# A change to a kernel

A Trainium2 kernel in raw Bass. Each change is traced through the code before it is run; then its result is given, and at the end why.

## The inputs

From the reference program:

~~~python
kernel_name = 'mk_seq_postln_d1_jaxref_r8_fe7d10'
~~~

The reference program's inputs, by name, type and shape:

~~~text
L0_attn_x: float32 [2, 1024, 128]
L0_attn_W_in: float32 [128, 512]
L0_attn_conv_w: float32 [256, 1, 4]
L0_attn_conv_b: float32 [256]
L0_attn_W_x: float32 [256, 32]
L0_attn_W_dt: float32 [256, 256]
L0_attn_b_dt: float32 [256]
L0_attn_A_log: float32 [16]
L0_attn_D: float32 [256]
L0_attn_W_out: float32 [256, 128]
L0_ffn_w_g: float32 [128, 8]
L0_ffn_c_fc: float32 [8, 128, 512]
L0_ffn_c_proj: float32 [8, 512, 128]
~~~

## The kernel

This version passes the check below. Parts that the changes do not touch are left out, as marked.

~~~python
from contextlib import ExitStack
import numpy as np
import concourse.bass as bass
from concourse import mybir
from concourse.alu_op_type import AluOpType as ALU
F32 = mybir.dt.float32
BF16 = mybir.dt.bfloat16
U32 = mybir.dt.uint32
ACT = mybir.ActivationFunctionType
AX = mybir.AxisListType
P = 128
BATCH, SEQ, D_MODEL = 2, 1024, 128
D_INNER, D_STATE, D_CONV = 256, 16, 4
TOKENS = BATCH * SEQ
DT = D_INNER // P
CH = 512
NCH = SEQ // CH
NQ = TOKENS // CH
TILES = TOKENS // P
TPC = CH // P
PAD = D_CONV - 1
N_EXP, TOP_K, D_HID = 8, 2, 512
# ... lines 23 to 35 left out
HALF = CAPACITY // 2
ROW_SETS = 4
RUNS = TOP_K * TILES
EPS = 1e-05
GROUPS = NQ
WIDE = D_MODEL + N_EXP
LAST = NQ * D_STATE - 1
# ... lines 43 to 48 stand in the diff
    def up(self, k=1):
        self.n += k
        return self.n
def layer_program(nc, x, W_in, channel_values, conv_rows, W_x, W_dt, A_log, W_out, w_g, c_fc, c_proj, out):
    with ExitStack() as ctx:
        def sb(name, shape, dt=F32):
            return ctx.enter_context(nc.sbuf_tensor(name, shape, dt))
        def sem(name):
            return ctx.enter_context(nc.semaphore(name))
# ... lines 58 to 60 left out
        w_in_sb = sb("w_in_sb", [P, 2 * D_INNER])
# ... lines 62 to 64 left out
        conv_w_sb = channel_sb[:, :, 0:D_CONV]
        conv_b_sb, b_dt_sb, d_sb = (channel_sb[:, :, D_CONV + k] for k in range(3))
        a_log_sb = sb("a_log_sb", [P, D_STATE])
        a_exp = sb("a_exp", [P, D_STATE])
        a_neg = sb("a_neg", [P, D_STATE])
        w_x_sb = sb("w_x_sb", [P, DT, 2 * D_STATE])
        w_x4 = sb("w_x4", [P, DT, 4, 2 * D_STATE])
        w_dt_sb = sb("w_dt_sb", [P, DT, D_INNER])
        w_out_sb = sb("w_out_sb", [P, DT, D_MODEL])
        w_out_t = sb("w_out_t", [P, DT, P])
        w_cat = sb("w_cat", [P, DT, WIDE])
        center = sb("center", [P, WIDE])
        w_g_sb = sb("w_g_sb", [P, N_EXP])
        ident = sb("ident", [P, P])
        diag_d = sb("diag_d", [P, DT, P])
        pick = sb("pick", [P, 2 * D_STATE], BF16)
        selector = sb("selector", [P, D_STATE, P], BF16)
# ... lines 82 to 85 left out
        KEEP_AT, OFFSET_AT = N_EXP, N_EXP + TOP_K * N_EXP * (1 + TPC)
        route_values = sb("route_values", [P, OFFSET_AT + TOP_K * TPC])
        def route_parts(values):
            return (values[:, 0:N_EXP], values[:, KEEP_AT:OFFSET_AT],
                    values[:, OFFSET_AT:OFFSET_AT + TOP_K * TPC].rearrange("p (k j) -> p k j", k=TOP_K))
        blank = sb("blank", [P, SLOTS // P // CLEARS, ROW])
# ... lines 92 to 98 stand in the diff
        u = sb("u", [P, DT, TOKENS])
        dt = sb("dt", [P, 2, DT, CH])
        dtu = sb("dtu", [P, 2, DT, CH])
        bc_sb = sb("bc_sb", [P, CH])
        bc_parts = sb("bc_parts", [P, TOKENS], BF16)
# ... lines 104 to 106 left out
        soft = sb("soft", [P, DT, CH])
        drive = sb("drive", [P, 2, DT, CH])
        state = sb("state", [P, RING, DT, CH])
# ... lines 110 to 157 left out
        psum = ctx.enter_context(nc.psum_tensor("psum", [P, 8, CH], F32))
        Y_BANK, B_BANK, A_BANK = 0, 2, 4
        W_BANKS = [6, 7, B_BANK]
# ... lines 161 to 165 left out
        RANKS_AT, RANKS = 2 * WIDE, (TOP_K + 1) * N_EXP * TPC
# ... lines 167 to 172 left out
        def x_of(q, k=PAD):
            b, c = divmod(q, NCH)
            return x_chan[:, b, c * CH + k:(c + 1) * CH + k]
# ... lines 176 to 181 stand in the diff
        conv_rows_loaded = sem("conv_rows_loaded")
        w_conv_made = sem("w_conv_made")
        w_mid_loaded = sem("w_mid_loaded")
# ... lines 185 to 200 stand in the diff
        soft_ready = sem("soft_ready")
# ... lines 202 to 204 left out
        w_taken = [sem(f"w_taken{i}") for i in range(3)]
        first_bc_taken = sem("first_bc_taken")
        bc_split = sem("bc_split")
        pick_made = sem("pick_made")
        w_x4_ready = sem("w_x4_ready")
        selector_ready = sem("selector_ready")
# ... lines 211 to 226 stand in the diff
        last_product_ready = sem("last_product_ready")
# ... lines 228 to 272 left out
        block = ctx.enter_context(nc.Block())
# ... lines 274 to 298 stand in the diff
                 {n: [n - 2] for n in range(4, D_STATE)} | LATE, {n: [n - 2] for n in range(9, D_STATE)} | LATER][q] for q in range(NQ)]
        @block.sync
        def _(sp):
# ... lines 302 to 308 stand in the diff
            blank_results = result_rows.rearrange("(g p r) d -> g p (r d)", g=CLEARS, p=P)
            def clear(g):
                sp.dma_start(blank_slots[g], blank[:, :, :].rearrange("p r d -> p (r d)")).then_inc(rows_cleared, 16)
                sp.dma_start(blank_results[g], zeros[:, :]).then_inc(rows_cleared, 16)
# ... lines 313 to 379 left out
        def _(pe):
            pe.wait_ge(ident_made, 2)
            def turn_x(q):
                pe.wait_ge(x_loaded[q], 16)
                if q >= 2:
                    pe.wait_ge(x_chan_ready[q - 2], 1)
# ... lines 386 to 397 stand in the diff
                b, c = divmod(q, NCH)
                for j in range(2):
                    t = PAD + c * CH + (2 * half + j) * P
                    last = nc.tensor.matmul(psum[:, bank, j * D_INNER:(j + 1) * D_INNER], x_chan[:, b, t:t + P], w_in_sb[:, D_INNER:],
                                            start=True, stop=True)
                return last
            def project_bc(q, bank):
                pe.wait_ge(u_ready, DT * (q + 1))
                for k in range(DT):
                    last = nc.tensor.matmul(psum[:, bank, :], w_x4[:, k, :, :].rearrange("p a b -> p (a b)"),
                                            u[:, k, q * CH:(q + 1) * CH], start=(k == 0), stop=(k == DT - 1))
                return last
            def project_dt(q, r, bank):
                for k in range(DT):
# ... lines 412 to 444 stand in the diff
                        nc.tensor.matmul(psum[:, Y_BANK + d, :], diag_d[:, d, :], u[:, d, q * CH:(q + 1) * CH],
# ... lines 446 to 475 left out
            def add_last():
                i = LAST % PRODUCTS
                for d in (1, 0):
# ... lines 479 to 482 left out
                    nc.tensor.matmul(psum[:, Y_BANK + d, :], ident[:, :], product[:, i, d, :],
                                     start=False, stop=True, skip_group_check=True).then_inc(summed, 1)
            def job_bank(name):
# ... lines 486 to 491 stand in the diff
                project_bc(q, bank).then_inc(made, 1)
            def dt_job(q, r):
                bank, made = job_bank(f"dt{q}{'ab'[r]}")
                project_dt(q, r, bank).then_inc(made, 1)
            def conv_job(q, d, taps):
                bank, made = job_bank(f"conv{q}{'ab'[d]}")
                for k in taps:
                    last = nc.tensor.matmul(psum[:, bank, :], w_conv[:, k, d * P:(d + 1) * P], x_of(q, k),
                                            start=(k == 0), stop=(k == D_CONV - 1))
                if D_CONV - 1 in taps:
                    last.then_inc(made, 1)
# ... lines 503 to 518 stand in the diff
                for j in range(2 * pair, 2 * pair + 2):
                    for k in range(DT):
                        nc.tensor.matmul(out_tile(q, j), y_chan[:, k, j * P:(j + 1) * P], w_cat[:, k, :], start=(k == 0), stop=False)
                    t = PAD + c * CH + j * P
                    last = nc.tensor.matmul(out_tile(q, j), x_chan[:, b, t:t + P], center[:, :], start=False, stop=True)
# ... lines 524 to 541 left out
            def count_choices(q):
                bank, made = job_bank(f"rank{q}")
                pe.wait_ge(chosen_ready, q + 1)
                at = ranks_psum(q)
# ... lines 546 to 548 left out
                nc.tensor.matmul(at[:, 1], minus_ones[:, :], marks_sum[:, 1, :, 0:TPC], start=False, stop=True)
                nc.tensor.matmul(at[:, 2], upto[:, :], marks[:, 1, :, 1:], start=True, stop=False)
# ... lines 551 to 602 stand in the diff
                        conv_job(3, 0, range(2 * (n - 9), 2 * (n - 8)))
                    if n == RANK[q]:
# ... lines 605 to 610 stand in the diff
# ... lines 611 to 674 left out
# ... lines 675 to 680 stand in the diff
            act.dma_start(w_dt_sb[:, :, :], W_dt.rearrange("(t p) m -> p t m", p=P)).then_inc(w_mid_loaded, 16)
# ... lines 682 to 721 stand in the diff
                return nc.scalar.activation(dt[:, q % 2, d, :], rows, ACT.Relu, bias=b_dt_sb[:, d:d + 1])
            act.wait_ge(act_step, step.up())
# ... lines 724 to 744 stand in the diff
                q, n = divmod(U, D_STATE)
                if q % NCH == 0:
                    act.wait_ge(scanned, DT * (U + 1))
                    nc.scalar.activation(carry[:, n, :], state[:, U % RING, :, CH - 1], ACT.Copy).then_inc(carried, 1)
            def job_made(name):
                bank, before = JOB[name]
                act.wait_ge(w_made[bank], before + 1)
                return psum[:, W_BANKS[bank], :], w_taken[bank]
# ... lines 753 to 759 left out
            def take_dt_job(q, d):
                rows, taken = job_made(f"dt{q}{'ab'[d]}")
                if d == 0:
# ... lines 763 to 769 stand in the diff
                act.wait_ge(act_step, step.n)
                nc.scalar.activation(soft[:, :, :], soft[:, :, :], ACT.Exp, scale=-1.0).then_inc(act_step, 1)
# ... lines 772 to 775 left out
            def take_conv(q, d):
                rows, taken = job_made(f"conv{q}{'ab'[d]}")
                nc.scalar.activation(u[:, d, q * CH:(q + 1) * CH], rows, ACT.Identity, bias=conv_b_sb[:, d:d + 1]).then_inc(taken, 1)
            def take_z(q, half):
                rows, taken = job_made(f"z{q}{'ab'[half]}")
                to = z_last[:, half, :] if q == NQ - 1 else z_tok[:, TPC * q + 2 * half:TPC * q + 2 * half + 2, :].rearrange("p j m -> p (j m)")
                nc.scalar.activation(to, rows, ACT.Copy).then_inc(taken, 1)
# ... lines 783 to 785 left out
            def silu_u(q):
                for d in "ab":
                    job_taken(f"conv{q}{d}")
                part = u[:, :, q * CH:(q + 1) * CH]
                nc.scalar.activation(part, part, ACT.Silu).then_inc(u_ready, DT)
            def silu_z(q):
                for half in "ab":
# ... lines 793 to 802 stand in the diff
                tiles = slice(TPC * q + 2 * pair, TPC * q + 2 * pair + 2)
                nc.scalar.activation(x1[:, tiles, :], rows[:, 0:2 * WIDE].rearrange("p (j m) -> p j m", m=WIDE)[:, :, 0:D_MODEL],
                                     ACT.Copy).then_inc(taken, 1)
# ... lines 806 to 830 left out
            def copy_sent(q):
                act.wait_ge(x1_ready, TPC * (q + 1))
                tiles = slice(TPC * q, TPC * (q + 1))
                nc.scalar.activation(sent[:, 1, tiles, 0:D_MODEL], sent[:, 0, tiles, 0:D_MODEL], ACT.Copy).then_inc(sent_copied, 1)
# ... lines 835 to 875 stand in the diff
                        carry_marks(q)
                    if n == SORT[q]:
# ... lines 878 to 884 left out
                    if n == EXPS[q]:
                        exponents(q - 1)
# ... lines 887 to 897 stand in the diff
# ... lines 898 to 932 left out
        def _(gp):
# ... lines 934 to 938 left out
            nc.gpsimd.memset(pick[:, :], 0.0).then_inc(gp_step, 1)
            for base in (0, 64, 96):
# ... lines 941 to 946 stand in the diff
            for d in range(DT):
# ... lines 948 to 954 stand in the diff
            gp.wait_ge(gp_step, step.up())
# ... lines 956 to 1006 left out
            def chain(ins):
                ins.then_inc(gp_step, 1)
                gp.wait_ge(gp_step, step.up())
# ... lines 1010 to 1049 left out
                                      oob_is_err=False).then_inc(seconds_sent if k else firsts_sent, 16)
# ... lines 1051 to 1067 stand in the diff
                        score(q - 1)
                    if n == ADD[q]:
# ... lines 1070 to 1072 left out
                    if q == 1 and n == PLACE[q]:
                        gp.wait_ge(rows_cleared, 16 * 2 * CLEARS)
# ... lines 1075 to 1082 stand in the diff
                for i in range(2):
# ... lines 1084 to 1093 left out
            for g in range(GROUPS):
                tiles = slice(TPC * g, TPC * (g + 1))
                gp.wait_ge(results_loaded[0][g], 16)
                nc.gpsimd.tensor_tensor(final[:, tiles, :], x1[:, tiles, :], results[:, tiles, :], ALU.add).then_inc(first_added, 1)
# ... lines 1098 to 1104 stand in the diff
                dve.wait_ge(dve_step, step.up())
# ... lines 1106 to 1137 stand in the diff
                    dve.wait_ge(dtu_ready, DT * (q + 1))
                dve.wait_ge(b_spread, U + 1)
                if U >= 2:
                    dve.wait_ge(scanned, DT * (U - 1))
                nc.vector.tensor_tensor(drive[:, U % 2, :, :], dtu[:, q % 2, :, :],
# ... lines 1143 to 1149 stand in the diff
                    reused = U - RING
                    if (reused // D_STATE) % NCH == 0:
                        dve.wait_ge(carried, reused // (NCH * D_STATE) * D_STATE + reused % D_STATE + 1)
                before = 0.0
# ... lines 1154 to 1160 stand in the diff
                dve.wait_ge(summed, DT * D_STATE * (q + 1))
                part = z_tok[:, TPC * q:TPC * (q + 1), :].rearrange("p j m -> p (j m)")
                nc.vector.tensor_tensor(part, part, psum[:, Y_BANK:Y_BANK + 2, :].rearrange("p a b -> p (a b)"), ALU.mult).then_inc(gated, 2)
# ... lines 1164 to 1266 left out
            def place_weights(q):
                bank, _ = JOB[f"rank{q}"]
                tiles = slice(TPC * q, TPC * (q + 1))
# ... lines 1270 to 1277 stand in the diff
            drives(0)
            for U in range(LAST + 1):
# ... lines 1280 to 1402 left out
~~~

## The check

Each version is built for the chip and then run in the instruction-level simulator with its race detector on. The run must end, and the outputs must be finite and agree with the reference within bounds. A version can fail by a data race, a semaphore race, a deadlock, NaN or inf, wrong values, a read of memory that it has not written, or a refusal by the build. The simulator fills memory that was never written with NaN and refuses most reads of bytes that still belong to an earlier tile.

## Change 1, to the kernel above

~~~diff
--- before.py
+++ after.py
@@ -43,6 +43,10 @@
 RING = 3
 PRODUCTS = 4
 C_SLOTS, C_PAIR = 4, 2
+PAUSES = (30, 60)
+FAR = tuple(U + 2 for U in PAUSES)
+def near(U):
+    return U - sum(m < U for m in FAR)
 class Tally:
     def __init__(self):
         self.n = 0
@@ -92,7 +96,6 @@
         zeros = sb("zeros", [P, RESULTS // P // CLEARS * D_MODEL])
         x_tok = sb("x_tok", [P, TILES, D_MODEL])
         x_chan = sb("x_chan", [P, BATCH, PAD + SEQ])
-        x_in = sb("x_in", [P, DT, PAD + NCH * CH])
         z_tok = sb("z_tok", [P, TILES - TPC, D_INNER])
         z_last = sb("z_last", [P, DT, CH])
         y_chan = sb("y_chan", [P, DT, CH])
@@ -176,6 +179,7 @@
         ident_made = sem("ident_made")
         consts_made = sem("consts_made")
         pads_made = sem("pads_made")
+        w_in_x_loaded = sem("w_in_x_loaded")
         x_loaded = [sem(f"x_loaded{q}") for q in range(NQ)]
         w_in_loaded = sem("w_in_loaded")
         vectors_loaded = sem("vectors_loaded")
@@ -185,16 +189,16 @@
         w_late_loaded = sem("w_late_loaded")
         x_turned = sem("x_turned")
         x_chan_ready = [sem(f"x_chan_ready{q}") for q in range(NQ)]
-        in_projected = [sem(f"in_projected{q}") for q in range(NCH)]
-        z_projected = [sem(f"z_projected{q}") for q in range(NCH)]
-        x_in_ready = sem("x_in_ready")
+        in_projected = sem("in_projected")
+        z_projected = sem("z_projected")
         z_ready = sem("z_ready")
         conv_done = sem("conv_done")
         u_ready = sem("u_ready")
         bc_projected = sem("bc_projected")
         dt_projected = sem("dt_projected")
         bc_rows_ready = sem("bc_rows_ready")
-        first_parts_ready = sem("first_parts_ready")
+        first_abs = sem("first_abs")
+        first_relu = sem("first_relu")
         c_stored = sem("c_stored")
         c_loaded = [sem(f"c_loaded{i}") for i in range(C_SLOTS)]
         bc_taken = sem("bc_taken")
@@ -211,16 +215,14 @@
         a_ready = sem("a_ready")
         diag_ready = sem("diag_ready")
         center_made = sem("center_made")
-        w_out_turned = sem("w_out_turned")
         w_out_t_ready = sem("w_out_t_ready")
-        w_cat_made = sem("w_cat_made")
-        w_cat_ready = sem("w_cat_ready")
         dve_step = sem("dve_step")
         act_step = sem("act_step")
         gp_step = sem("gp_step")
         b_spread = sem("b_spread")
         drive_ready = sem("drive_ready")
         decay_ready = sem("decay_ready")
+        far_decay_ready = sem("far_decay_ready")
         scanned = sem("scanned")
         carried = sem("carried")
         product_ready = sem("product_ready")
@@ -274,25 +276,27 @@
         x_rows = x.rearrange("b (j p) d -> p (b j) d", p=P)
         out_rows = out.rearrange("b (j p) d -> p (b j) d", p=P)
         LAST_BANKS = [[0, 1, 6, 7, 2], [3, 4, 5, 0, 1]]
-        JOBS = [("bc1", 0), ("dt1a", 1), ("dt1b", 0), ("conv2a", 1), ("conv2b", 0), ("z2a", 1), ("z2b", 0), ("z3a", 1), ("z3b", 0),
+        JOBS = [("conv1a", 0), ("conv1b", 1), ("z1a", 0), ("z1b", 1), ("bc1", 0), ("dt1a", 1), ("dt1b", 0), ("conv2a", 1), ("conv2b", 0),
+                ("z2a", 1), ("z2b", 0), ("wout", 1), ("wcat", 0),
                 ("bc2", 1), ("dt2a", 0), ("dt2b", 1), ("y0a", 0), ("y0b", 1), ("out0a", 0), ("out0b", 1), ("conv3a", 0), ("rank0", 1),
                 ("conv3b", 0),
                 ("bc3", 1), ("dt3a", 0), ("dt3b", 1), ("y1a", 0), ("y1b", 1), ("out1a", 0), ("out1b", 1), ("rank1", 1),
-                ("y2a", 0), ("y2b", 1), ("out2a", 0), ("out2b", 1), ("rank2", 1),
+                ("y2a", 0), ("y2b", 1), ("out2a", 0), ("out2b", 1), ("z3a", 0), ("rank2", 1), ("z3b", 0),
                 ("out3a", 0), ("out3b", 1), ("rank3", 2)]
+        BEHIND_FAR = {"bc3": FAR[0], "dt3a": FAR[0], "out3a": FAR[1], "out3b": FAR[1]}
         JOB = {name: (bank, sum(b == bank for _, b in JOBS[:k])) for k, (name, bank) in enumerate(JOBS)}
         GATE = [0, 2, 2, 2]
-        TURN = [0, 4, 4, 3]
-        OUT = [0, 6, 6, 5]
-        SORT = [0, 8, 8, 7]
-        MARK = [0, 9, 9, 8]
-        SQUARE = [0, 9, 9, 8]
-        RANK = [0, 10, 10, 9]
-        SCORE = [0, 10, 10, 9]
-        EXPS = [0, 11, 11, 10]
-        ADD = [0, 11, 11, 10]
-        SHARE = [0, 12, 12, 11]
-        PLACE = [0, 13, 13, 12]
+        TURN = [None, (4, 4), (4, 5), (3, 3)]
+        OUT = [0, 6, 7, 5]
+        SORT = [0, 8, 9, 7]
+        MARK = [0, 9, 10, 8]
+        SQUARE = [0, 9, 10, 8]
+        RANK = [0, 10, 11, 9]
+        SCORE = [0, 10, 11, 9]
+        EXPS = [0, 11, 12, 10]
+        ADD = [0, 11, 12, 10]
+        SHARE = [0, 12, 13, 11]
+        PLACE = [0, 13, 14, 12]
         LATE = {3: [0, 1]}
         LATER = {3: [], 4: [0], 5: [1], 6: [2], 7: [3, 4], 8: [5, 6]}
         SUMS = [[{n: [n - 2] for n in range(2, D_STATE)}, {n: [n - 2] for n in range(4, D_STATE)} | LATE,
@@ -302,7 +306,7 @@
             for q in range(NQ):
                 sp.dma_start(x_tok[:, TPC * q:TPC * (q + 1), :], x_rows[:, TPC * q:TPC * (q + 1), :]).then_inc(x_loaded[q], 16)
                 if q == 0:
-                    sp.dma_start(w_in_sb[:, :], W_in).then_inc(w_in_loaded, 16)
+                    sp.dma_start(w_in_sb[:, D_INNER:], W_in[:, D_INNER:]).then_inc(w_in_loaded, 16)
             sp.dma_start(w_out_sb[:, :, :], W_out.rearrange("(t p) m -> p t m", p=P)).then_inc(w_late_loaded, 16)
             sp.dma_start(w_g_sb[:, :], w_g).then_inc(w_late_loaded, 16)
             blank_slots = slot_rows.rearrange("(g p r) d -> g p (r d)", g=CLEARS, p=P)
@@ -386,12 +390,11 @@
                 for j in range(TPC):
                     last = nc.tensor.transpose(psum[:, W_BANKS[q % 2], j * P:(j + 1) * P], x_tok[:, TPC * q + j, :], ident[:, :])
                 last.then_inc(x_turned, 1)
-            X_BANKS, Z_BANKS = [Y_BANK, A_BANK], [B_BANK, Y_BANK]
-            def project_x(q):
-                pe.wait_ge(x_chan_ready[q], 1)
+            Z_BANK, BC_BANK = B_BANK, B_BANK + 1
+            def project_x():
+                pe.wait_ge(x_chan_ready[0], 1)
                 for d in range(DT):
-                    nc.tensor.matmul(psum[:, X_BANKS[q] + d, :], w_in_sb[:, d * P:(d + 1) * P], x_of(q),
-                                     start=True, stop=True).then_inc(in_projected[q], 1)
+                    nc.tensor.matmul(psum[:, Y_BANK + d, :], w_in_sb[:, d * P:(d + 1) * P], x_of(0), start=True, stop=True).then_inc(in_projected, 1)
             def project_z(q, half, bank):
                 if q == NQ - 1:
                     return nc.tensor.matmul(psum[:, bank, :], w_in_sb[:, (DT + half) * P:(DT + half + 1) * P], x_of(q), start=True, stop=True)
@@ -412,33 +415,33 @@
                     last = nc.tensor.matmul(psum[:, bank, :], w_dt_sb[:, k, r * P:(r + 1) * P],
                                             u[:, k, q * CH:(q + 1) * CH], start=(k == 0), stop=(k == DT - 1))
                 return last
-            for _ in range(10):
-                nc.tensor.transpose(psum[:, Y_BANK, 0:P], ident[:, :], ident[:, :])
+            for _ in range(5):
+                nc.tensor.matmul(psum[:, Y_BANK, 0:P], ident[:, :], ident[:, :], start=True, stop=True)
             turn_x(0)
+            pe.wait_ge(w_in_x_loaded, 16)
+            project_x()
             pe.wait_ge(w_in_loaded, 16)
-            project_x(0)
+            for half in range(2):
+                project_z(0, half, Z_BANK + half).then_inc(z_projected, 1)
             turn_x(1)
-            for d in range(DT):
-                project_z(0, d, Z_BANKS[0] + d).then_inc(z_projected[0], 1)
-            project_x(1)
-            turn_x(2)
-            pe.wait_ge(x_in_ready, DT)
-            for d in range(DT):
-                project_z(1, d, Z_BANKS[1] + d).then_inc(z_projected[1], 1)
+            pe.wait_ge(w_x4_ready, 1)
+            for k in range(DT):
+                pe.wait_ge(u_ready, k + 1)
+                if k == 0:
+                    pe.wait_ge(z_ready, DT)
+                part = u[:, k, 0:CH]
+                for r in range(DT):
+                    last = nc.tensor.matmul(psum[:, A_BANK + r, :], w_dt_sb[:, k, r * P:(r + 1) * P], part, start=(k == 0), stop=(k == DT - 1))
+                    if k:
+                        last.then_inc(dt_projected, 1)
+                    if r == 0:
+                        last = nc.tensor.matmul(psum[:, BC_BANK, :], w_x4[:, k, :, :].rearrange("p a b -> p (a b)"), part,
+                                                start=(k == 0), stop=(k == DT - 1))
+                        if k:
+                            last.then_inc(bc_projected, 1)
+                if k == 0:
+                    turn_x(2)
             turn_x(3)
-            pe.wait_ge(w_x4_ready, 1)
-            pe.wait_ge(x_chan_ready[2], 1)
-            project_bc(0, W_BANKS[0]).then_inc(bc_projected, 1)
-            pe.wait_ge(x_in_ready, DT * NCH)
-            for r in range(DT):
-                project_dt(0, r, A_BANK + r).then_inc(dt_projected, 1)
-            pe.wait_ge(w_late_loaded, 32)
-            pe.wait_ge(center_made, 1)
-            pe.wait_ge(x_chan_ready[NQ - 1], 1)
-            for k in range(DT):
-                nc.tensor.transpose(psum[:, W_BANKS[1], k * P:(k + 1) * P], w_out_sb[:, k, :], ident[:, :])
-            nc.tensor.matmul(psum[:, W_BANKS[1], DT * P:DT * P + N_EXP], center[:, 0:D_MODEL], w_g_sb[:, :],
-                             start=True, stop=True).then_inc(w_out_turned, 1)
             def start_y(q):
                 for d in range(DT):
                     if q == NQ - 1:
@@ -486,6 +489,8 @@
                 bank, before = JOB[name]
                 if before:
                     pe.wait_ge(w_taken[bank], before)
+                if name in BEHIND_FAR:
+                    pe.wait_ge(scanned, DT * (BEHIND_FAR[name] + 1))
                 return W_BANKS[bank], w_made[bank]
             def bc_job(q):
                 bank, made = job_bank(f"bc{q}")
@@ -503,16 +508,32 @@
             def z_job(q, half):
                 bank, made = job_bank(f"z{q}{'ab'[half]}")
                 project_z(q, half, bank).then_inc(made, 1)
-            def turn_y(q):
+            def turn_w_out():
+                bank, made = job_bank("wout")
+                pe.wait_ge(w_late_loaded, 32)
+                pe.wait_ge(center_made, 1)
+                for k in range(DT):
+                    nc.tensor.transpose(psum[:, bank, k * P:(k + 1) * P], w_out_sb[:, k, :], ident[:, :])
+                nc.tensor.matmul(psum[:, bank, DT * P:DT * P + N_EXP], center[:, 0:D_MODEL], w_g_sb[:, :], start=True, stop=True).then_inc(made, 1)
+            def center_w_out():
+                bank, made = job_bank("wcat")
+                pe.wait_ge(w_out_t_ready, 1)
+                pe.wait_ge(w_taken[JOB["wout"][0]], JOB["wout"][1] + 1)
+                for k in range(DT):
+                    last = nc.tensor.matmul(psum[:, bank, k * WIDE:(k + 1) * WIDE], w_out_t[:, k, :], center[:, :], start=True, stop=True)
+                last.then_inc(made, 1)
+            def turn_y(q, d):
                 pe.wait_ge(gated, 2 * (q + 1))
-                for d in range(DT):
-                    bank, made = job_bank(f"y{q}{'ab'[d]}")
-                    for j in range(TPC):
-                        last = nc.tensor.transpose(psum[:, bank, j * P:(j + 1) * P], z_tok[:, TPC * q + j, d * P:(d + 1) * P], ident[:, :])
-                    last.then_inc(made, 1)
+                bank, made = job_bank(f"y{q}{'ab'[d]}")
+                for j in range(TPC):
+                    last = nc.tensor.transpose(psum[:, bank, j * P:(j + 1) * P], z_tok[:, TPC * q + j, d * P:(d + 1) * P], ident[:, :])
+                last.then_inc(made, 1)
             def project_out(q, pair):
                 for d in "ab":
                     turned, before = JOB[f"y{q}{d}"]
+                    pe.wait_ge(w_taken[turned], before + 1)
+                if q == 0:
+                    turned, before = JOB["wcat"]
                     pe.wait_ge(w_taken[turned], before + 1)
                 bank, made = job_bank(f"out{q}{'ab'[pair]}")
                 b, c = divmod(q, NCH)
@@ -551,52 +572,55 @@
                 nc.tensor.matmul(at[:, 2], ones[:, :], marks_sum[:, 1, :, 0:TPC], start=False, stop=False)
                 nc.tensor.matmul(at[:, 2], ones[:, :], marks_sum[:, 0, :, TPC:TPC + 1].to_broadcast([P, N_EXP, TPC]),
                                  start=False, stop=True).then_inc(made, 1)
-            pe.wait_ge(w_out_t_ready, 2)
-            for k in range(DT):
-                last = nc.tensor.matmul(psum[:, W_BANKS[1], k * WIDE:(k + 1) * WIDE], w_out_t[:, k, :], center[:, :], start=True, stop=True)
-            last.then_inc(w_cat_made, 1)
+            pe.wait_ge(x_chan_ready[2], 1)
+            pe.wait_ge(w_conv_made, 1)
+            conv_job(1, 0, range(D_CONV))
             pe.wait_ge(selector_ready, 1)
             pe.wait_ge(first_bc_taken, 1)
-            pe.wait_ge(z_ready, DT * NCH)
             spread_b(0)
             spread_b(1)
             pe.wait_ge(diag_ready, DT)
             start_y(0)
-            pe.wait_ge(w_cat_ready, 1)
+            pe.wait_ge(x_chan_ready[3], 1)
             for U in range(LAST + 1):
                 q, n = divmod(U, D_STATE)
                 if 2 <= U + 1 <= LAST:
                     spread_b(U + 1)
                 if q and n < 2:
                     add_to_y(U - 2)
-                if q == NQ - 1 and n == TURN[q]:
-                    turn_y(q - 1)
+                if q == NQ - 1 and n == TURN[q][0]:
+                    for d in range(DT):
+                        turn_y(q - 1, d)
                 if q and n == 3:
                     pe.wait_ge(gated, 2 * q)
                     start_y(q)
                 for k in SUMS[q].get(n, []):
                     add_to_y(q * D_STATE + k)
                 if q == 0:
-                    if n == 0:
+                    if n <= 1:
+                        conv_job(1, 1, range(2 * n, 2 * n + 2))
+                    elif n <= 3:
+                        z_job(1, n - 2)
+                    elif n == 4:
                         bc_job(1)
-                    elif n <= 2:
-                        dt_job(1, n - 1)
                     elif n <= 6:
-                        pe.wait_ge(w_conv_made, 1)
-                        conv_job(2, 0, [n - 3])
+                        dt_job(1, n - 5)
                     elif n <= 10:
-                        conv_job(2, 1, [n - 7])
+                        conv_job(2, (n - 7) // 2, range((n - 7) % 2 * 2, (n - 7) % 2 * 2 + 2))
                     elif n <= 12:
                         z_job(2, n - 11)
-                    elif n <= 14:
-                        z_job(3, n - 13)
+                    elif n == 13:
+                        turn_w_out()
+                    elif n == 15:
+                        center_w_out()
                 else:
-                    if n == 0 and q < NQ - 1:
+                    if n == q - 1 and q < NQ - 1:
                         bc_job(q + 1)
-                    elif n in (1, 2) and q < NQ - 1:
-                        dt_job(q + 1, n - 1)
-                    if n == TURN[q] and q < NQ - 1:
-                        turn_y(q - 1)
+                    elif n in (q, q + 1) and q < NQ - 1:
+                        dt_job(q + 1, n - q)
+                    for d in range(DT):
+                        if n == TURN[q][d] and q < NQ - 1:
+                            turn_y(q - 1, d)
                     if n in (OUT[q], OUT[q] + 1):
                         project_out(q - 1, n - OUT[q])
                     if q == 1 and n in (9, 10):
@@ -605,6 +629,8 @@
                         count_choices(q - 1)
                     if q == 1 and n in (12, 13):
                         conv_job(3, 1, range(2 * (n - 12), 2 * (n - 11)))
+                    if q == NQ - 1 and n in (9, 11):
+                        z_job(3, (n - 9) // 2)
             project_last_x()
             add_to_y(LAST - 1)
             add_last()
@@ -675,6 +701,7 @@
         @block.scalar
         def _(act):
             step = Tally()
+            act.dma_start(w_in_sb[:, 0:D_INNER], W_in[:, 0:D_INNER]).then_inc(w_in_x_loaded, 16)
             act.dma_start(channel_sb[:, :, :], channel_values).then_inc(vectors_loaded, 16)
             act.dma_start(a_log_sb[:, :], A_log.partition_broadcast(P)).then_inc(vectors_loaded, 16)
             act.dma_start(w_x_sb[:, :, :], W_x.rearrange("(t p) m -> p t m", p=P)).then_inc(w_mid_loaded, 16)
@@ -682,40 +709,23 @@
             act.dma_start(conv_rows_sb[:, :, :].rearrange("p k d -> p (k d)"),
                           conv_rows.rearrange("k d -> (k d)").partition_broadcast(P)).then_inc(conv_rows_loaded, 16)
             act.preload_act_table(ACT.Silu)
-            act.wait_ge(pick_made, 1)
-            nc.scalar.activation(selector[:, :, :], pick[:, 0:D_STATE].unsqueeze(2).to_broadcast([P, D_STATE, P]),
-                                 ACT.Copy).then_inc(selector_ready, 1)
-            def copy_x_in(q):
-                for d in range(DT):
-                    act.wait_ge(in_projected[q], d + 1)
-                    nc.scalar.activation(x_in[:, d, PAD + q * CH:PAD + (q + 1) * CH], psum[:, [Y_BANK, A_BANK][q] + d, :],
-                                         ACT.Copy).then_inc(x_in_ready, 1)
-            def activate_z(q):
-                act.wait_ge(z_projected[q], DT)
-                bank = [B_BANK, Y_BANK][q]
-                nc.scalar.activation(z_tok[:, TPC * q:TPC * (q + 1), :].rearrange("p j m -> p (j m)"),
-                                     psum[:, bank:bank + DT, :].rearrange("p a b -> p (a b)"), ACT.Silu).then_inc(z_ready, DT)
-            def activate_u(q):
-                for d in range(DT):
-                    act.wait_ge(conv_done, DT * q + d + 1)
-                    part = u[:, d, q * CH:(q + 1) * CH]
-                    nc.scalar.activation(part, part, ACT.Silu).then_inc(u_ready, 1)
+            def activate_z():
+                act.wait_ge(z_projected, DT)
+                nc.scalar.activation(z_tok[:, 0:TPC, :].rearrange("p j m -> p (j m)"),
+                                     psum[:, B_BANK:B_BANK + DT, :].rearrange("p a b -> p (a b)"), ACT.Silu).then_inc(z_ready, DT)
+            def activate_u(d):
+                act.wait_ge(conv_done, d + 1)
+                nc.scalar.activation(u[:, d, 0:CH], u[:, d, 0:CH], ACT.Silu).then_inc(u_ready, 1)
             def copy_x(q):
                 act.wait_ge(x_turned, q + 1)
                 nc.scalar.activation(x_of(q), psum[:, W_BANKS[q % 2], :], ACT.Copy).then_inc(x_chan_ready[q], 1)
-            copy_x_in(0)
-            activate_z(0)
-            copy_x_in(1)
+            activate_z()
+            activate_u(0)
+            copy_x(1)
             copy_x(2)
-            activate_z(1)
-            copy_x(3)
-            act.wait_ge(vectors_loaded, 16 * 2)
-            activate_u(0)
-            act.wait_ge(bc_projected, 1)
-            nc.scalar.activation(bc_sb[:, :], psum[:, W_BANKS[0], :], ACT.Copy).then_inc(bc_rows_ready, 1)
-            nc.scalar.activation(bc_parts[:, 0:CH], psum[:, W_BANKS[0], :], ACT.Copy).then_inc(first_parts_ready, 1)
             activate_u(1)
             act.preload_act_table_set("natural_log_exp_and_others")
+            act.wait_ge(vectors_loaded, 16 * 2)
             nc.scalar.activation(a_exp[:, :], a_log_sb[:, :], ACT.Exp).then_inc(act_step, 1)
             def take_dt(q, d, rows):
                 nc.scalar.activation(soft[:, d, :], rows, ACT.Abs, bias=b_dt_sb[:, d:d + 1]).then_inc(act_step, 1)
@@ -724,21 +734,29 @@
             nc.scalar.mul(a_neg[:, :], a_exp[:, :], -1.0).then_inc(a_ready, 1)
             for d in range(DT):
                 act.wait_ge(dt_projected, d + 1)
-                take_dt(0, d, psum[:, A_BANK + d, :]).then_inc(act_step, 1)
-                act.wait_ge(act_step, step.up(2) - 1)
+                nc.scalar.activation(soft[:, d, :], psum[:, A_BANK + d, :], ACT.Abs, bias=b_dt_sb[:, d:d + 1]).then_inc(first_abs, 1)
+                act.wait_ge(first_abs, d + 1)
                 nc.scalar.activation(soft[:, d, :], soft[:, d, :], ACT.Exp, scale=-1.0).then_inc(act_step, 1)
                 act.wait_ge(act_step, step.up())
                 nc.scalar.activation(soft[:, d, :], soft[:, d, :], ACT.Ln, bias=1.0).then_inc(soft_ready, 1)
-            act.wait_ge(w_out_turned, 1)
-            nc.scalar.activation(w_out_t[:, :, :].rearrange("p k m -> p (k m)"), psum[:, W_BANKS[1], 0:DT * P], ACT.Copy).then_inc(w_out_t_ready, 1)
-            nc.scalar.activation(center[:, D_MODEL:WIDE], psum[:, W_BANKS[1], DT * P:DT * P + N_EXP], ACT.Copy).then_inc(w_out_t_ready, 1)
             def decays(U):
                 q, n = divmod(U, D_STATE)
                 for d in range(DT):
-                    if n == 0:
+                    if n <= 1:
                         act.wait_ge(dt_ready, DT * q + d + 1)
+                    if U == 0:
+                        act.wait_ge(first_relu, d + 1)
+                    if U in FAR:
+                        if d == 0:
+                            for i in range(2):
+                                name = [name for name, first in BEHIND_FAR.items() if first == U and JOB[name][0] == i][0]
+                                act.wait_ge(w_taken[i], JOB[name][1])
+                        nc.scalar.activation(psum[:, W_BANKS[d], :], dt[:, q % 2, d, :], ACT.Exp,
+                                             scale=a_neg[:, n:n + 1]).then_inc(far_decay_ready, 1)
+                        continue
                     if U:
-                        act.wait_ge(scanned, DT * (U - 1) + d + 1)
+                        before = U - 2 if U - 1 in FAR else U - 1
+                        act.wait_ge(scanned, DT * before + d + 1)
                     nc.scalar.activation(psum[:, A_BANK + d, :], dt[:, q % 2, d, :], ACT.Exp,
                                          scale=a_neg[:, n:n + 1]).then_inc(decay_ready, 1)
             def keep_last(U):
@@ -763,7 +781,8 @@
                     act.wait_ge(dt_ready, DT * q)
                     act.wait_ge(dtu_ready, DT * q)
                     if q >= 2:
-                        act.wait_ge(decay_ready, DT * D_STATE * (q - 1))
+                        act.wait_ge(decay_ready, DT * near(D_STATE * (q - 1)))
+                        act.wait_ge(far_decay_ready, DT * (D_STATE * (q - 1) - near(D_STATE * (q - 1))))
                 take_dt(q, d, rows).then_inc(taken, 1)
                 step.up()
             def soften_exp(q):
@@ -793,10 +812,9 @@
                     job_taken(f"z{q}{half}")
                 part = z_last[:, :, :] if q == NQ - 1 else z_tok[:, TPC * q:TPC * (q + 1), :]
                 nc.scalar.activation(part, part, ACT.Silu).then_inc(z_ready, DT)
-            def copy_y(q):
-                for d in range(DT):
-                    rows, taken = job_made(f"y{q}{'ab'[d]}")
-                    nc.scalar.activation(y_chan[:, d, :], rows, ACT.Copy).then_inc(taken, 1)
+            def copy_y(q, d):
+                rows, taken = job_made(f"y{q}{'ab'[d]}")
+                nc.scalar.activation(y_chan[:, d, :], rows, ACT.Copy).then_inc(taken, 1)
             def take_out(q, pair):
                 act.wait_ge(logits_copied, 2 * q + pair + 1)
                 rows, taken = job_made(f"out{q}{'ab'[pair]}")
@@ -835,41 +853,69 @@
             def carry_marks(q):
                 act.wait_ge(ranks_taken, q)
                 nc.scalar.activation(marks[:, 0:TOP_K, :, 0], marks_sum[:, :, :, TPC], ACT.Copy).then_inc(marks_carried, 1)
+            def take_w_out():
+                rows, taken = job_made("wout")
+                nc.scalar.activation(w_out_t[:, :, :].rearrange("p k m -> p (k m)"), rows[:, 0:DT * P], ACT.Copy).then_inc(w_out_t_ready, 1)
+                nc.scalar.activation(center[:, D_MODEL:WIDE], rows[:, DT * P:DT * P + N_EXP], ACT.Copy).then_inc(taken, 1)
+            def take_w_cat():
+                rows, taken = job_made("wcat")
+                nc.scalar.activation(w_cat[:, :, :].rearrange("p k m -> p (k m)"), rows[:, 0:DT * WIDE], ACT.Copy).then_inc(taken, 1)
             act.wait_ge(a_ready, 1)
             decays(0)
-            act.wait_ge(w_cat_made, 1)
-            nc.scalar.activation(w_cat[:, :, :].rearrange("p k m -> p (k m)"), psum[:, W_BANKS[1], 0:DT * WIDE], ACT.Copy).then_inc(w_cat_ready, 1)
             for U in range(LAST + 1):
                 q, n = divmod(U, D_STATE)
-                if U < LAST:
+                if U in PAUSES:
+                    if q == 1:
+                        take_conv(3, 1)
+                    else:
+                        take_z(3, 1)
+                    decays(U + 2)
+                if U < LAST and U + 1 not in FAR:
                     decays(U + 1)
                 keep_last(U)
+                if U in PAUSES:
+                    act.preload_act_table(ACT.Silu)
+                    if q == 1:
+                        silu_u(3)
+                    else:
+                        silu_z(3)
+                    act.preload_act_table_set("natural_log_exp_and_others")
                 if q < NQ - 1:
-                    if n == 1:
+                    first = 5 if q == 0 else q
+                    if n == first:
                         take_bc(q + 1)
-                    elif n in (2, 3):
-                        take_dt_job(q + 1, n - 2)
-                    elif n == 4:
+                    elif n in (first + 1, first + 2):
+                        take_dt_job(q + 1, n - first - 1)
+                    elif n == first + 3:
                         soften_exp(q + 1)
-                    elif n == (5 if q == 0 else 6):
+                    elif n == (first + 4 if q == 0 else first + 5):
                         soften_log(q + 1)
                 if q == 0:
-                    if n in (7, 11):
-                        take_conv(2, (n - 7) // 4)
+                    if n == 0:
+                        take_conv(1, 0)
+                    elif n == 2:
+                        take_conv(1, 1)
+                        act.preload_act_table(ACT.Silu)
+                        silu_u(1)
+                        act.preload_act_table_set("natural_log_exp_and_others")
+                    elif n in (3, 4):
+                        take_z(1, n - 3)
+                    elif n in (9, 11):
+                        take_conv(2, (n - 9) // 2)
                     elif n in (12, 13):
                         take_z(2, n - 12)
                     elif n == 14:
-                        take_z(3, 0)
+                        take_w_out()
                     elif n == 15:
-                        take_z(3, 1)
                         act.preload_act_table(ACT.Silu)
                         silu_u(2)
+                        silu_z(1)
                         silu_z(2)
-                        silu_z(3)
                         act.preload_act_table_set("natural_log_exp_and_others")
                 else:
-                    if n == TURN[q] + 1:
-                        copy_y(q - 1)
+                    for d in range(DT):
+                        if n == TURN[q][d] + 1:
+                            copy_y(q - 1, d)
                     if q >= 2 and n == 1:
                         carry_marks(q - 1)
                     if q == NQ - 1 and n == EXPS[q] + 2:
@@ -887,11 +933,10 @@
                         normalize_first(q - 1)
                     if n == EXPS[q] + 1:
                         copy_sent(q - 1)
-                    if q == 1 and n == 14:
-                        take_conv(3, 1)
-                        act.preload_act_table(ACT.Silu)
-                        silu_u(3)
-                        act.preload_act_table_set("natural_log_exp_and_others")
+                    if q == 1 and n == 0:
+                        take_w_cat()
+                    if q == NQ - 1 and n == 10:
+                        take_z(3, 0)
             square(NQ - 1)
             guess_root(NQ - 1)
             exponents(NQ - 1)
@@ -941,6 +986,8 @@
                 gp.wait_ge(gp_step, step.up())
                 nc.gpsimd.affine_select(out=pick[:, :], in_=pick[:, :], compare_op=ALU.not_equal, fill=1.0, base=-base,
                                         pattern=[[-1, 2 * D_STATE]], channel_multiplier=1).then_inc(pick_made if base == 96 else gp_step, 1)
+            gp.wait_ge(pick_made, 1)
+            nc.gpsimd.tensor_copy(selector[:, :, :], pick[:, 0:D_STATE].unsqueeze(2).to_broadcast([P, D_STATE, P])).then_inc(selector_ready, 1)
             gp.wait_ge(w_mid_loaded, 32)
             nc.gpsimd.tensor_copy(w_x4[:, :, :, :], w_x_sb[:, :, :].unsqueeze(2).to_broadcast([P, DT, 4, 2 * D_STATE])).then_inc(w_x4_ready, 1)
             gp.wait_ge(vectors_loaded, 16 * 2)
@@ -948,7 +995,7 @@
                 nc.gpsimd.tensor_tensor(diag_d[:, d, :], ident[:, :], d_sb[:, d:d + 1].to_broadcast([P, P]), ALU.mult).then_inc(diag_ready, 1)
             nc.gpsimd.tensor_scalar(center[:, 0:D_MODEL], ident[:, :], 1.0, -1.0 / D_MODEL, ALU.mult, ALU.add).then_inc(center_made, 1)
             gp.wait_ge(conv_rows_loaded, 16)
-            gp.wait_ge(w_in_loaded, 16)
+            gp.wait_ge(w_in_x_loaded, 16)
             nc.gpsimd.tensor_tensor(w_conv[:, :, :], conv_rows_sb[:, :, :],
                                     w_in_sb[:, 0:D_INNER].unsqueeze(1).to_broadcast([P, D_CONV, D_INNER]), ALU.mult).then_inc(w_conv_made, 1)
             nc.gpsimd.memset(blank[:, :, :], 0.0).then_inc(gp_step, 1)
@@ -1051,17 +1098,17 @@
             def scatter_some(q, first, count):
                 for i in range(first, first + count):
                     scatter(i // TPC, TPC * q + i % TPC)
-            EARLY = D_STATE - PLACE[1]
+            EARLY = [D_STATE - n for n in PLACE]
             U_PLACE = (NQ - 1) * D_STATE + PLACE[NQ - 1]
             for U in range(LAST + 1):
                 q, n = divmod(U, D_STATE)
                 multiply(U)
                 if q < NQ - 1:
-                    if n == 2:
+                    if n == (6 if q == 0 else q + 1):
                         split_bc(q + 1)
-                    elif n == 7:
+                    elif n == (10 if q == 0 else 6 + q):
                         finish_dt(q + 1)
-                    elif n == 9:
+                    elif n == (11 if q == 0 else 8 + q):
                         times_u(q + 1)
                 if q:
                     if n == SCORE[q]:
@@ -1075,8 +1122,8 @@
                         gp.wait_ge(sent_tagged, 1)
                     if n >= PLACE[q] and U < LAST - 1:
                         scatter_some(q - 1, n - PLACE[q], 1)
-                    if q >= 2 and n < RUNS // NQ - EARLY:
-                        scatter_some(q - 2, n + EARLY, 1)
+                    if q >= 2 and n < RUNS // NQ - EARLY[q - 1]:
+                        scatter_some(q - 2, n + EARLY[q - 1], 1)
             scatter_some(NQ - 2, LAST - 1 - U_PLACE, RUNS // NQ - (LAST - 1 - U_PLACE))
             scatter_some(NQ - 1, 0, RUNS // NQ)
             for g in range(PAIRS):
@@ -1098,7 +1145,6 @@
         @block.vector
         def _(dve):
             step = Tally()
-            nc.vector.memset(x_in[:, :, 0:PAD], 0.0).then_inc(pads_made, 1)
             nc.vector.memset(x_chan[:, :, 0:PAD], 0.0).then_inc(pads_made, 1)
             def chain(ins):
                 ins.then_inc(dve_step, 1)
@@ -1106,32 +1152,33 @@
             def copy_x(q):
                 dve.wait_ge(x_turned, q + 1)
                 nc.vector.tensor_copy(x_of(q), psum[:, W_BANKS[q % 2], :]).then_inc(x_chan_ready[q], 1)
-            def convolve(q):
-                for d in range(DT):
-                    dve.wait_ge(x_in_ready, DT * q + d + 1)
-                    nc.vector.tensor_scalar(u[:, d, q * CH:(q + 1) * CH], x_in[:, d, q * CH:(q + 1) * CH],
-                                            conv_w_sb[:, d, 0:1], conv_b_sb[:, d:d + 1], ALU.mult, ALU.add).then_inc(dve_step, 1)
-                for k in range(1, D_CONV):
-                    first = step.up(DT) - DT
-                    for d in range(DT):
-                        dve.wait_ge(dve_step, first + d + 1)
-                        part = u[:, d, q * CH:(q + 1) * CH]
-                        nc.vector.scalar_tensor_tensor(part, x_in[:, d, q * CH + k:(q + 1) * CH + k], conv_w_sb[:, d, k:k + 1], part,
-                                                       ALU.mult, ALU.add).then_inc(conv_done if k == PAD else dve_step, 1)
+            def convolve(d):
+                dve.wait_ge(in_projected, d + 1)
+                rows = psum[:, Y_BANK + d, :]
+                chain(nc.vector.tensor_scalar(u[:, d, 0:CH], rows, conv_w_sb[:, d, PAD:PAD + 1], conv_b_sb[:, d:d + 1], ALU.mult, ALU.add))
+                for s in range(1, D_CONV):
+                    part = u[:, d, s:CH]
+                    last = nc.vector.scalar_tensor_tensor(part, rows[:, 0:CH - s], conv_w_sb[:, d, PAD - s:D_CONV - s], part, ALU.mult, ALU.add)
+                    if s < PAD:
+                        chain(last)
+                last.then_inc(conv_done, 1)
             def split_bc():
                 at = slice(0, CH)
-                dve.wait_ge(first_parts_ready, 1)
+                rows = psum[:, B_BANK + 1, :]
+                dve.wait_ge(bc_projected, 1)
+                nc.vector.tensor_copy(bc_sb[:, :], rows).then_inc(bc_rows_ready, 1)
+                chain(nc.vector.tensor_copy(bc_parts[:, at], rows))
                 dve.wait_ge(bc_rows_ready, 1)
                 chain(nc.vector.tensor_tensor(bc_rest[64:, :], bc_sb[64:, :], bc_parts[64:, at], ALU.subtract))
                 chain(nc.vector.tensor_copy(bc_parts[64:, at], bc_rest[64:, :]))
                 nc.vector.tensor_tensor(bc_parts[96:, at], bc_rest[96:, :], bc_parts[96:, at], ALU.subtract).then_inc(first_bc_taken, 1)
             copy_x(0)
-            copy_x(1)
             dve.wait_ge(vectors_loaded, 16 * 2)
-            dve.wait_ge(pads_made, 2)
+            dve.wait_ge(pads_made, 1)
             convolve(0)
             convolve(1)
             split_bc()
+            copy_x(3)
             def drives(U):
                 q, n = divmod(U, D_STATE)
                 if n == 0:
@@ -1143,7 +1190,12 @@
                                         psum[:, B_BANK + U % 2, :].unsqueeze(1).to_broadcast([P, DT, CH]), ALU.mult).then_inc(drive_ready, 1)
             def scan(U, d):
                 q, n = divmod(U, D_STATE)
-                dve.wait_ge(decay_ready, DT * U + d + 1)
+                if U in FAR:
+                    dve.wait_ge(far_decay_ready, DT * FAR.index(U) + d + 1)
+                    decay = psum[:, W_BANKS[d], :]
+                else:
+                    dve.wait_ge(decay_ready, DT * near(U) + d + 1)
+                    decay = psum[:, A_BANK + d, :]
                 dve.wait_ge(drive_ready, U + 1)
                 if U >= RING:
                     dve.wait_ge(product_ready, U - RING + 1)
@@ -1154,7 +1206,7 @@
                 if q % NCH:
                     dve.wait_ge(carried, q // NCH * D_STATE + n + 1)
                     before = carry[:, n, d:d + 1]
-                nc.vector.tensor_tensor_scan(state[:, U % RING, d, :], psum[:, A_BANK + d, :], drive[:, U % 2, d, :], before,
+                nc.vector.tensor_tensor_scan(state[:, U % RING, d, :], decay, drive[:, U % 2, d, :], before,
                                              ALU.mult, ALU.add).then_inc(scanned, 1)
             def gate(q):
                 dve.wait_ge(z_ready, DT * (q + 1))
@@ -1270,8 +1322,11 @@
                 dve.wait_ge(weight_ready, q + 1)
                 nc.vector.tensor_tensor(sent[:, :, tiles, ROW_WEIGHT], weight[:, :, :], kept_of(q), ALU.mult).then_inc(w_taken[bank], 1)
             for d in range(DT):
+                dve.wait_ge(first_abs, d + 1)
+                nc.vector.tensor_scalar(dt[:, 0, d, :], psum[:, A_BANK + d, :], b_dt_sb[:, d:d + 1], 0.0, ALU.add, ALU.max).then_inc(first_relu, 1)
+            for d in range(DT):
                 dve.wait_ge(soft_ready, d + 1)
-                dve.wait_ge(act_step, 4 + 3 * d)
+                dve.wait_ge(first_relu, d + 1)
                 nc.vector.tensor_tensor(dt[:, 0, d, :], dt[:, 0, d, :], soft[:, d, :], ALU.add).then_inc(dt_ready, 1)
                 dve.wait_ge(dt_ready, d + 1)
                 nc.vector.tensor_tensor(dtu[:, 0, d, :], dt[:, 0, d, :], u[:, d, 0:CH], ALU.mult).then_inc(dtu_ready, 1)
~~~

### Trace

1. The hunks in order.
- Adds `PAUSES`, `FAR` = (32, 62), `near`; drops `x_in`.
- Adds `w_in_x_loaded`, `first_abs`, `first_relu`, `far_decay_ready`; turns `in_projected` and `z_projected` into single semaphores; drops `w_out_turned`, `w_cat_made` and `w_cat_ready`.
- Rewrites `JOBS` on banks 6 and 7, adds `BEHIND_FAR`, shifts the stage tables; `TURN` holds pairs.
- Splits the W_in load between SP and ACT.
- PE: new prologue; w_out work becomes jobs; new loop timing.
- ACT: new prologue, far decays, pauses.
- GpSimd: builds `selector`; later split, finish and times steps; `EARLY` is a list.
- DVE: convolution from PSUM, bc copy, first relu, far scan operand.

2. Is the convolution right without padding? `convolve(d)` writes all 512 columns of `u[:, d]` with tap 3 and the bias, then for s = 1, 2, 3 adds `rows[:, 0:CH - s]` times column `PAD-s` into `u[:, d, s:CH]`. Column t gets w3·x[t] + w2·x[t-1] + w1·x[t-2] + w0·x[t-3], and early columns take no term, which equals zero padding. Each update is chained on `dve_step` until s = 3, which raises `conv_done`. One tensor comes from PSUM and one from SBUF, within the Trainium skill's limit of one PSUM tensor input per VectorE instruction.

3. Who writes the first operands? `project_x` waits for `w_in_x_loaded` 16 and `x_chan_ready[0]`. `project_z(0)` waits for `w_in_loaded` 16, the other column half. `w_conv` reads only columns 0:D_INNER, and its wait is moved to `w_in_x_loaded`. PE reads `w_dt_sb` with no wait of its own, but `w_x4_ready` follows GpSimd's `w_mid_loaded` 32, which covers both loads. Pads are made before `convolve`, and PE sees `x_chan_ready[3]` from the same DVE queue before conv2.

4. Prologue banks. Warmup and x use 0 and 1; z uses 2 and 3; transposes use 6, 7, 6, 7. BC takes bank 3 after `z_ready` 2, so ACT has finished reading it. Bank 6 for `turn_x(2)` waits for `x_chan_ready[0]`; bank 7 for `turn_x(3)` waits for `x_chan_ready[1]`. conv1a on bank 6 waits for `x_chan_ready[2]`; conv1b on bank 7 comes after the wait on `x_chan_ready[3]`. `spread_b(0)` and `spread_b(1)` reuse 2 and 3 after `z_ready` and `first_bc_taken`, and the latter follows both DVE copies of bank 3. `start_y(0)` overwrites 0 and 1 behind the same signal, after both convolutions.

5. Can the prologue deadlock? PE needs `u_ready` 1, from ACT after activate_z and `conv_done` 1. ACT then waits on `copy_x(1)` (x_turned 2, already issued) and `copy_x(2)` (x_turned 3, issued after k = 0). Then `activate_u(1)` releases k = 1, and `bc_projected` releases DVE. `copy_x(3)` on DVE needs only `turn_x(3)`. The chain ends.

6. First dt: do ACT and DVE collide on banks 4 and 5? Abs raises `first_abs` d+1 and DVE's relu waits for it. `decays(0)` rewrites the bank after `dt_ready` and `first_relu` d+1. `soft` is added after `soft_ready`. `act_step` is now 1 for a_exp, then 2 and 3 for the two Exps, matching `step.up()`; the old literal `4 + 3 * d` is gone.

7. q = 0 jobs by hand. Bank 0: conv1a (taken U=0), z1a (PE 2, ACT 3), bc1 (4, 5), dt1b (6, 7), conv2b (9–10, 11), z2b (12, 13), wcat (15, U=16). Bank 1: conv1b (0–1, 2), z1b (3, 4), dt1a (5, 6), conv2a (7–8, 9), z2a (11, 12), wout (13, 14). Every predecessor is taken before its successor is needed, and PE spreads B for U+1 before blocking. `u_ready` reaches 4 at U=2, which bc1 needs, and 6 at U=15, which bc2 needs. `z_ready` goes 2, 4, 6 at U=15 and 8 at U=60, in the order `gate` counts.

8. w_out: `center_w_out` waits for `w_out_t_ready` 1 and the taken count raised by the second copy, which writes `center[:, D_MODEL:]`. `project_out(0)` waits for wcat taken. Both reads are covered.

9. q = 1 and 2: dt2a at PE n=1 waits for wcat taken at ACT n=0. y0a and y0b at n=4 follow dt takes at 2 and 3. In q = 2, bc3/dt3a/dt3b at 1, 2, 3 are taken at 2, 3, 4; y1a at 4 and y1b at 5 follow those. `copy_y` uses n = 5 and 6, and OUT is 7.

10. Far decay arithmetic. `near(32)` = 32 and `near(33)` = 32, so scan 33 waits for `decay_ready` 65 + d; decays 0..31 give 64, so the next pair is 33's. `decays(33)` takes `before` = 31, the last scan reading the A bank. Scan 62 uses FAR.index 1, waits 3 + d; `near(63)` = 61, and decays except 32 and 62 match. `take_dt_job(3)` asks 64 near and 0 far, which cover all decays that read dt slot 1.

11. May banks 6 and 7 be occupied at U=30? `decays(32)` waits for the takes before dt3a (conv3b, taken just above) and before bc3 (rank0). PE's bc3 and dt3a then wait for `scanned` 66, both scans of 32. At U=60 the predecessors are z3b, taken just above, and rank2; out3a and out3b wait for `scanned` 126. No other W job falls between.

12. Could ACT wait for ever on rank0 or rank2? DVE's `place_weights` releases them; its loop position is left out. `SHARE` is n=12 for q=1 and 11 for q=3, `PLACE` 13 and 12, so a placement by `PLACE` needs scans up to 29 and 60. Their decays are issued at ACT U=28 and 59, ahead of the blocking wait. ACT's exponents and sent copy come at n = 11, 12 and 10, 11, also earlier. Only a placement after scan 31 or 61 would close a cycle; the printed lines do not show one.

13. Does PE at U=33 starve scan 32? Its B row was spread at PE U=31, its drive needs dtu(2), and the product it needs is 29's. Nothing comes from behind PE's wait. For scan 62, PE waits after the loop, with B rows all spread.

14. Scatter counts: EARLY = [16, 3, 2, 4]. q0 sends 3 then 5; q1 sends 2 then 6; q2 sends 2 in the loop and 6 after it. Each is 8 of 8. `selector` on GpSimd is SBUF to SBUF after `pick_made`, which is legal.

15. Weighing: no fault follows from the printed lines. The riskiest access is ACT writing decays into banks 6 and 7, closed by `act.wait_ge(w_taken[i], JOB[name][1])` and by PE's wait on `scanned`. The remaining doubt is the unseen position of `place_weights` and other unseen uses of changed tables, with a hang as the likeliest alternative. The forecast is a pass.

Verdict before the run: it passes the check (chance of passing: 82 in 100).

### Result

The version passed the check. It also gave the right result on a Trainium2 chip.

## Why change 1 passed

A near version failed with a data race:

~~~text
RaceCondition: Single-core race (core 0)
READ(center) without proper synchronization with prior op WRITE(center) which is Activation instruction #85, but this READ is only synchronized with Activation instructions through #84.
Prior Instruction I-1736 : ACT Activation out=[dt.float32@center_set+128:[[136, 128], [1, 8]]] in=[dt.float32@psum_set+3840:[[4096, 128], [1, 8]], 0, 1, 0] func=ActivationFunctionType.Copy  update:S[w_taken1]++1
[cut]
~~~

From that version to this one:

~~~diff
--- before.py
+++ after.py
@@ -519,4 +519,5 @@
                 bank, made = job_bank("wcat")
                 pe.wait_ge(w_out_t_ready, 1)
+                pe.wait_ge(w_taken[JOB["wout"][0]], JOB["wout"][1] + 1)
                 for k in range(DT):
                     last = nc.tensor.matmul(psum[:, bank, k * WIDE:(k + 1) * WIDE], w_out_t[:, k, :], center[:, :], start=True, stop=True)
~~~

The easiest break is the hand-over of `center` to `center_w_out`. In `take_w_out` ACT makes two copies. The first fills `w_out_t` and raises `w_out_t_ready`; the second fills `center[:, D_MODEL:WIDE]` and raises only `taken`, which for "wout" is `w_taken[1]`.

The "wcat" matmul on PE reads `center[:, :]`, all 136 columns. Its `job_bank` wait concerns bank 0, since "wcat" lives there, so it says nothing of the second copy. The added `pe.wait_ge(w_taken[JOB["wout"][0]], JOB["wout"][1] + 1)` does. Five bank-1 jobs precede "wout" (conv1b, z1b, dt1a, conv2a, z2a), so it waits for 6, which only the second copy brings.

The near version lacks that line. Its message names a write at `center_set+128`, eight wide, from `psum_set+3840` (bank 7, column 256), updating `w_taken1`: this is the second copy. PE was ordered only through #84, likely the first copy. Before the change both copies raised `w_out_t_ready` and PE waited for 2.

The rule comes from the code and the message: a wait orders a reader through the compute instruction whose increment it needs, and behind none that comes later.

The trace in hindsight. The forecast was right. Step 8 decided it: it asks for both `w_out_t_ready` 1 and the taken count "raised by the second copy", the line the near version lacks. Step 12 rested on left-out lines, the loop position of `place_weights`; the clean run settles that no wait cycle closes there. Step 15 ranked the far decays in banks 6 and 7 as riskiest; PE's waits behind them, recounted, are 66 and 126 on `scanned`, and the run raised no fault on them.

To carry over. When two copies that shared one counter are moved into a job scheme with different semaphores, check that the reader of both results is ordered behind the second copy too, for example by a wait for its own increment, especially where the reader's bank differs from the copied one.
